# A change to a kernel

A Trainium2 kernel in Tile for eight cores. Each change is traced through the code before it is run; then its result is given, and at the end why.

## The inputs

From the reference program:

~~~python
kernel_name = 'mk_macaron_d1_jaxref_r8_4d0f70'
~~~

The reference program's inputs, by name, type and shape, before any split over the cores:

~~~text
L0_attn_x: bfloat16 [16, 512, 128]
L0_attn_norm_w: bfloat16 [4, 128]
L0_attn_Win: bfloat16 [4, 128, 512]
L0_attn_conv_w: bfloat16 [4, 256, 4]
L0_attn_conv_b: bfloat16 [4, 256]
L0_attn_Wx: bfloat16 [4, 256, 96]
L0_attn_Wdt: bfloat16 [4, 64, 256]
L0_attn_bdt: bfloat16 [4, 256]
L0_attn_A_log: bfloat16 [4, 256, 16]
L0_attn_Dp: bfloat16 [4, 256]
L0_attn_Wblk: bfloat16 [4, 256, 128]
L0_attn_Wout: bfloat16 [128, 128]
L0_attn_bout: bfloat16 [128]
L0_ffn_Ws: bfloat16 [128, 8]
L0_ffn_bs: bfloat16 [8]
L0_ffn_Wg: bfloat16 [8, 128, 344]
L0_ffn_Wu: bfloat16 [8, 128, 344]
L0_ffn_Wd: bfloat16 [8, 344, 128]
~~~

## The kernel

This version passes the check below.

~~~python
import concourse.bass as bass
from concourse import mybir
F32 = mybir.dt.float32
BF = mybir.dt.bfloat16
U32 = mybir.dt.uint32
AF = mybir.ActivationFunctionType
ALU = mybir.AluOpType
ENG = mybir.EngineType
NL = 4
NS = 16
T = 512
SEQ = 2
FCH = [(0, 128), (128, 128), (256, 88)]
NE = 8
EPS = 1e-5
def input_shard_spec():
    return {"L0_attn_x": (("core_a", "core_b", "hbm"), None, None)}
def kernel(tc, ins, outs):
    nc = tc.nc
    out = outs[0]
    I = {k[3:]: v for k, v in ins.items()}
    from contextlib import ExitStack
    with ExitStack() as st:
        cst = st.enter_context(tc.sbuf_pool(name="cst", bufs=1))
        wk = st.enter_context(tc.sbuf_pool(name="wk", bufs=2))
        ps = st.enter_context(tc.psum_pool(name="ps", bufs=1))
        dr = st.enter_context(tc.tile_pool(name="dr", bufs=2, space=bass.MemoryType.DRAM))
        V, S, G, P = nc.vector, nc.scalar, nc.gpsimd, nc.tensor
        def m_tile(name, shape=(128, T), dt=F32):
            return ps.tile(list(shape), dt, name=name, tag="m", bufs=3)
        def db_tile(name, shape=(128, T), dt=F32):
            return ps.tile(list(shape), dt, name=name, tag="db", bufs=3)
        def y_tile(name, shape=(128, T), dt=F32):
            return ps.tile(list(shape), dt, name=name, tag="y", bufs=2)
        xin = cst.tile([128, SEQ, 4, 128], BF, name="xin")
        x_v = I["attn_x"][:, :, :].rearrange("s (p t) d -> s p t d", p=128)
        for s in range(SEQ):
            nc.sync.dma_start(out=xin[:, s], in_=x_v[s])
        Ws = cst.tile([128, NE], BF, name="Ws")
        nc.sync.dma_start(out=Ws[:], in_=I["ffn_Ws"][:, :])
        bsb = cst.tile([128, NE], BF, name="bsb")
        nc.sync.dma_start(out=bsb[:], in_=I["ffn_bs"][:][None, :].to_broadcast([128, NE]))
        Wg = cst.tile([128, NE, 344], BF, name="Wg")
        Wu = cst.tile([128, NE, 344], BF, name="Wu")
        Wd = cst.tile([128, NE, 3, 128], BF, name="Wd")
        wg_v = I["ffn_Wg"][:, :, :].rearrange("e d f -> d e f")
        wu_v = I["ffn_Wu"][:, :, :].rearrange("e d f -> d e f")
        for h in range(4):
            nc.sync.dma_start(out=Wg[:, 2 * h:2 * h + 2], in_=wg_v[:, 2 * h:2 * h + 2])
            nc.sync.dma_start(out=Wu[:, 2 * h:2 * h + 2], in_=wu_v[:, 2 * h:2 * h + 2])
        nc.sync.dma_start(out=Wd[:, :, 0], in_=I["ffn_Wd"][:, 0:128, :].rearrange("e f d -> f e d"))
        nc.sync.dma_start(out=Wd[:, :, 1], in_=I["ffn_Wd"][:, 128:256, :].rearrange("e f d -> f e d"))
        nc.sync.dma_start(out=Wd[0:88, :, 2], in_=I["ffn_Wd"][:, 256:344, :].rearrange("e f d -> f e d"))
        Win = cst.tile([128, NL, 512], BF, name="Win")
        nc.sync.dma_start(out=Win[:], in_=I["attn_Win"][:, :, :].rearrange("l d f -> d l f"))
        vecs = cst.tile([32, 128], BF, name="vecs")
        V.memset(vecs[:], 0.0)
        nc.sync.dma_start(out=vecs[0:4], in_=I["attn_norm_w"][:, :])
        nc.sync.dma_start(out=vecs[4:12], in_=I["attn_conv_b"][:, :].rearrange("l (c p) -> (l c) p", p=128))
        nc.sync.dma_start(out=vecs[12:20], in_=I["attn_Dp"][:, :].rearrange("l (c p) -> (l c) p", p=128))
        nc.sync.dma_start(out=vecs[20:21], in_=I["attn_bout"][:][None, :])
        cw = wk.tile([128, NL, 256, 4], BF, name="cw", tag="D")
        nc.sync.dma_start(out=cw[:], in_=I["attn_conv_w"][:, :, :].rearrange("l c k -> (l c k)")[None, :].to_broadcast([128, NL * 1024]).rearrange("p (l c k) -> p l c k", l=NL, k=4))
        Wx = cst.tile([128, NL, 2, 96], BF, name="Wx")
        nc.sync.dma_start(out=Wx[:], in_=I["attn_Wx"][:, :, :].rearrange("l (c p) f -> p l c f", p=128))
        Wdt = cst.tile([128, NL, 256], BF, name="Wdt")
        V.memset(Wdt[:], 0.0)
        nc.sync.dma_start(out=Wdt[0:64], in_=I["attn_Wdt"][:, :, :].rearrange("l r f -> r l f"))
        nc.sync.dma_start(out=Wdt[96:97], in_=I["attn_bdt"][:, :][None, :, :])
        Alog = cst.tile([128, NL, 2, NS], BF, name="Alog")
        nc.sync.dma_start(out=Alog[:], in_=I["attn_A_log"][:, :, :].rearrange("l (c p) n -> p l c n", p=128))
        Wb = cst.tile([128, NL, 2, 128], BF, name="Wb")
        nc.sync.dma_start(out=Wb[:], in_=I["attn_Wblk"][:, :, :].rearrange("l (c p) f -> p l c f", p=128))
        Wo = cst.tile([128, 128], BF, name="Wo")
        nc.sync.dma_start(out=Wo[:], in_=I["attn_Wout"][:, :])
        onesf = cst.tile([128, 128], F32, name="onesf")
        V.memset(onesf[:], 1.0)
        idf = cst.tile([128, 128], F32, name="idf")
        G.affine_select(idf[:], onesf[:], pattern=[[1, 128]], compare_op=ALU.is_equal, fill=0.0, base=0, channel_multiplier=-1)
        idb = cst.tile([128, 128], BF, name="idb")
        V.tensor_copy(idb[:], idf[:])
        cen = cst.tile([128, 128], F32, name="cen")
        V.tensor_scalar(cen[:], idf[:], -1.0 / 128, None, ALU.add)
        avg = cst.tile([128, 128], BF, name="avg")
        V.memset(avg[:], 1.0 / 128)
        eps = cst.tile([128, 1], F32, name="eps")
        V.memset(eps[:], EPS)
        one1 = cst.tile([128, 1], F32, name="one1")
        V.memset(one1[:], 1.0)
        iot = cst.tile([128, NE], F32, name="iot")
        G.iota(iot[:], pattern=[[1, NE]], base=0, channel_multiplier=0, allow_small_or_imprecise_dtypes=True)
        xd = []
        for s in range(SEQ):
            t = cst.tile([128, T], BF, name=f"xd{s}")
            V.memset(t[:], 0.0)
            V.memset(t[96:97, :], 1.0)
            xd.append(t)
        xnp = []
        for s in range(SEQ):
            t = cst.tile([128, 4 + T], BF, name=f"xnp{s}")
            V.memset(t[:, 0:4], 0.0)
            xnp.append(t)
        hres = [cst.tile([128, T], F32, name=f"h{s}") for s in range(SEQ)]
        x0 = [cst.tile([128, T], F32, name=f"x0{s}") for s in range(SEQ)]
        x1 = [cst.tile([128, T], F32, name=f"x1{s}") for s in range(SEQ)]
        x2 = x0
        mine = [cst.tile([128, 4, 128], BF, name=f"mine{s}") for s in range(SEQ)]
        st.enter_context(tc.manual_schedule(engines={ENG.PE, ENG.Activation, ENG.DVE, ENG.Pool}))
        def perm(ap):
            return ap.rearrange("d (t p) -> d t p", t=4)
        def nat(ap):
            return ap.rearrange("d (p t) -> d t p", t=4)
        def load_x(s):
            pt = m_tile("pt", (128, 4, 128), BF)
            for t in range(4):
                P.transpose(pt[:, t, :], xin[:, s, t, :], idb[:])
            S.activation(x0[s][:], pt[:].rearrange("d t p -> d (t p)"), AF.Copy)
        def layernorm(src, dst, view):
            cp = db_tile("cp")
            P.matmul(cp[:], cen[:], src[:], start=True, stop=True)
            sq = wk.tile([128, T], BF, name="sq")
            S.activation(sq[:], cp[:], AF.Square)
            vp = m_tile("vp")
            P.matmul(vp[:], avg[:], sq[:], start=True, stop=True)
            rs = wk.tile([128, T], F32, name="rs")
            S.activation(rs[:], vp[:], AF.Ln, bias=eps[:])
            S.activation(rs[:], rs[:], AF.Exp, scale=-0.5)
            if view is None:
                V.tensor_tensor(dst, cp[:], rs[:], ALU.mult)
            else:
                V.tensor_tensor(dst, view(cp[:]), view(rs[:]), ALU.mult)
        def router(xn):
            lp = m_tile("lp", (128, 4, NE))
            for t in range(4):
                P.matmul(lp[:, t, :], xn[:, t * 128:t * 128 + 128], Ws[:], start=True, stop=True)
            lg = wk.tile([128, 4, NE], F32, name="lg")
            V.tensor_tensor(lg[:], lp[:], bsb[:, None, :].to_broadcast([128, 4, NE]), ALU.add)
            mx = wk.tile([128, 4, 8], F32, name="mx")
            ix = wk.tile([128, 4, 8], U32, name="ix")
            for t in range(4):
                V.max(mx[:, t, :], lg[:, t, :])
                V.max_index(ix[:, t, :], mx[:, t, :], lg[:, t, :])
            ixf = wk.tile([128, 4, 2], F32, name="ixf")
            V.tensor_copy(ixf[:], ix[:, :, 0:2])
            dd = wk.tile([128, 4], F32, name="dd")
            V.tensor_tensor(dd[:], mx[:, :, 0], mx[:, :, 1], ALU.subtract)
            th = wk.tile([128, 4], F32, name="th")
            S.activation(th[:], dd[:], AF.Tanh, scale=0.5)
            pr = wk.tile([128, 2, 4], F32, name="pr")
            V.tensor_scalar(pr[:, 0, :], th[:], 0.25, 0.25, ALU.mult, ALU.add)
            V.tensor_scalar(pr[:, 1, :], th[:], -0.25, 0.25, ALU.mult, ALU.add)
            c0 = wk.tile([128, 4, NE], F32, name="c0")
            c1 = wk.tile([128, 4, NE], F32, name="c1")
            cb = wk.tile([128, 4, NE], BF, name="cb")
            io = iot[:, None, :].to_broadcast([128, 4, NE])
            for k, c in ((0, c0), (1, c1)):
                V.tensor_tensor(c[:], io, ixf[:, :, k:k + 1].to_broadcast([128, 4, NE]), ALU.is_equal)
                V.tensor_tensor(c[:], c[:], pr[:, k, :, None].to_broadcast([128, 4, NE]), ALU.mult)
            V.tensor_tensor(cb[:], c0[:], c1[:], ALU.add)
            return cb
        def ffn(xn, cb):
            acc = y_tile("acc")
            work = [(e, c) for e in range(NE) for c in range(3)]
            xs = {}
            sg = {}
            up = {}
            hT = {}
            def scale_x(e):
                cp = m_tile("cbp")
                for t in range(4):
                    P.matmul(cp[:, t * 128:t * 128 + 128], cb[:, t, e:e + 1].to_broadcast([128, 128]), idb[:], start=True, stop=True)
                xs[e] = wk.tile([128, T], BF, name="xs", bufs=3)
                V.tensor_tensor(xs[e][:], xn[:], cp[:], ALU.mult)
            def gate(i):
                e, c = work[i]
                f0, fw = FCH[c]
                gp = m_tile("gp")
                P.matmul(gp[0:fw], Wg[:, e, f0:f0 + fw], xn[:], start=True, stop=True)
                sg[i] = wk.tile([128, T], BF, name="sg", bufs=4)
                S.activation(sg[i][0:fw], gp[0:fw], AF.Silu)
                up[i] = db_tile("up")
                P.matmul(up[i][0:fw], Wu[:, e, f0:f0 + fw], xs[e][:], start=True, stop=True)
            def mul(i):
                e, c = work[i]
                f0, fw = FCH[c]
                hT[i] = wk.tile([128, T], BF, name="hT", bufs=5)
                V.tensor_tensor(hT[i][0:fw], sg[i][0:fw], up[i][0:fw], ALU.mult)
            def down(i):
                e, c = work[i]
                f0, fw = FCH[c]
                P.matmul(acc[:], Wd[0:fw, e, c, :], hT[i][0:fw], start=(i == 0), stop=(i == len(work) - 1))
            scale_x(0)
            for i in range(len(work) + 3):
                if i < len(work):
                    if i % 3 == 0 and work[i][0] + 1 < NE:
                        scale_x(work[i][0] + 1)
                    gate(i)
                if 1 <= i < len(work) + 1:
                    mul(i - 1)
                if i >= 3:
                    down(i - 3)
            return acc
        xn1 = [cst.tile([128, T], BF, name=f"xn1{s}") for s in range(SEQ)]
        for s in range(SEQ):
            load_x(s)
        for s in range(SEQ):
            layernorm(x0[s], xn1[s][:], None)
        vp = db_tile("vecp", (128, 32), BF)
        P.transpose(vp[:], vecs[:], idb[0:32, 0:32])
        vec = cst.tile([128, 32], F32, name="vec")
        V.tensor_copy(vec[:], vp[:])
        A = cst.tile([128, NL, 2, NS], F32, name="A")
        S.activation(A[:], Alog[:], AF.Exp)
        G.tensor_scalar(A[:], A[:], -1.0, None, ALU.mult)
        Wn = Win
        Wc = cst.tile([128, NL, 4, 256], BF, name="Wc")
        for l in range(NL):
            G.tensor_tensor(Wn[:, l, :], Win[:, l, :], vec[:, l:l + 1].to_broadcast([128, 512]), ALU.mult)
            for k in range(4):
                G.tensor_tensor(Wc[:, l, k, :], Wn[:, l, 0:256], cw[:, l, :, k], ALU.mult)
        dD = cst.tile([128, NL * 2, 128], BF, name="dD")
        G.affine_select(dD[:], vec[:, 12:20, None].to_broadcast([128, 8, 128]), pattern=[[0, 8], [1, 128]], compare_op=ALU.is_equal, fill=0.0, base=0, channel_multiplier=-1)
        cbs = [router(xn1[s]) for s in range(SEQ)]
        for s in range(SEQ):
            acc = ffn(xn1[s], cbs[s])
            V.tensor_tensor(x1[s][:], x0[s][:], acc[:], ALU.add)
        for s in range(SEQ):
            layernorm(x1[s], nat(hres[s][:]), perm)
        class Job:
            pass
        def pre(s, l):
            j = Job()
            j.s, j.l = s, l
            h = hres[s]
            sq = wk.tile([128, T], BF, name="sq")
            S.activation(sq[:], h[:], AF.Square)
            yield j
            vp = m_tile("vp")
            P.matmul(vp[:], avg[:], sq[:], start=True, stop=True)
            rs = wk.tile([128, T], F32, name="rs")
            S.activation(rs[:], vp[:], AF.Ln, bias=eps[:])
            S.activation(rs[:], rs[:], AF.Exp, scale=-0.5)
            yield j
            xn = xnp[s]
            V.tensor_tensor(xn[:, 4:], h[:], rs[:], ALU.mult)
            yield j
            j.xc = wk.tile([128, 2, T], BF, name="xc")
            j.zs = wk.tile([128, 2, T], BF, name="zs")
            cps = []
            for c in range(2):
                cp = m_tile("cvp")
                for k in range(4):
                    P.matmul(cp[:], Wc[:, l, k, c * 128:c * 128 + 128], xn[:, 1 + k:1 + k + T], start=(k == 0), stop=(k == 3))
                cps.append(cp)
            zp0 = m_tile("zp")
            P.matmul(zp0[:], Wn[:, l, 256:384], xn[:, 4:], start=True, stop=True)
            yield j
            for c in range(2):
                S.activation(j.xc[:, c, :], cps[c][:], AF.Silu, bias=vec[:, 4 + l * 2 + c:5 + l * 2 + c])
            S.activation(j.zs[:, 0, :], zp0[:], AF.Silu)
            zp1 = m_tile("zp")
            P.matmul(zp1[:], Wn[:, l, 384:512], xn[:, 4:], start=True, stop=True)
            S.activation(j.zs[:, 1, :], zp1[:], AF.Silu)
            yield j
            xp = m_tile("xp")
            for c in range(2):
                P.matmul(xp[0:64], Wx[:, l, c, 0:64], j.xc[:, c, :], start=(c == 0), stop=(c == 1))
            cp = m_tile("cp2")
            for c in range(2):
                P.matmul(cp[0:16], Wx[:, l, c, 80:96], j.xc[:, c, :], start=(c == 0), stop=(c == 1))
            bp = m_tile("bp", (128, 4, NS))
            for t in range(4):
                for c in range(2):
                    P.matmul(bp[:, t, :], j.xc[:, c, t * 128:t * 128 + 128], Wx[:, l, c, 64:80], start=(c == 0), stop=(c == 1))
            S.activation(xd[s][0:64], xp[0:64], AF.Copy)
            Csb = wk.tile([16, T], BF, name="Csb")
            S.activation(Csb[:], cp[0:16], AF.Copy)
            Bt = wk.tile([128, 4, NS], BF, name="Bt")
            S.activation(Bt[:], bp[:], AF.Copy)
            yield j
            cd = dr.tile([NS, T], BF, name="cd")
            nc.sync.dma_start(out=cd[:], in_=Csb[:])
            j.C = wk.tile([128, NS, T], BF, name="Cbc")
            nc.sync.dma_start(out=j.C[:], in_=cd[:].rearrange("n t -> (n t)")[None, :].to_broadcast([128, NS * T]).rearrange("p (n t) -> p n t", n=NS))
            dps = []
            for c in range(2):
                dp = m_tile("dp")
                P.matmul(dp[:], Wdt[0:97, l, c * 128:c * 128 + 128], xd[s][0:97], start=True, stop=True)
                dps.append(dp)
            yield j
            vm = wk.tile([128, 2, T], F32, name="vm", bufs=1)
            for c in range(2):
                V.tensor_scalar(vm[:, c, :], dps[c][:], 40.0, None, ALU.min)
            yield j
            S.activation(vm[:], vm[:], AF.Exp)
            S.activation(vm[:], vm[:], AF.Ln, bias=one1[:])
            yield j
            j.dl = wk.tile([128, 2, T], BF, name="dl")
            for c in range(2):
                V.tensor_tensor(j.dl[:, c, :], dps[c][:], vm[:, c, :], ALU.max)
            du = wk.tile([128, 2, T], BF, name="du")
            V.tensor_tensor(du[:], j.dl[:], j.xc[:], ALU.mult)
            yield j
            j.duT = wk.tile([128, 4, 256], BF, name="duT")
            tp = m_tile("tp", (128, 4, 256), BF)
            for t in range(4):
                for c in range(2):
                    P.transpose(tp[:, t, c * 128:c * 128 + 128], du[:, c, t * 128:t * 128 + 128], idb[:])
            yield j
            S.activation(j.duT[:], tp[:], AF.Copy)
            j.D = wk.tile([128, 4, NS, 128], BF, name="D")
            for t in range(4):
                G.affine_select(j.D[:, t], Bt[:, t, :, None].to_broadcast([128, NS, 128]), pattern=[[0, NS], [1, 128]], compare_op=ALU.is_equal, fill=0.0, base=0, channel_multiplier=-1)
                yield j
        def main(j, side, every_n, on_dve):
            s, l = j.s, j.l
            items = [(c, n) for c in range(2) for n in range(NS)]
            N = len(items)
            da, db, hh, hc = {}, {}, {}, {}
            yp = {}
            LA, LAG = 2, 4
            j.yz = wk.tile([128, 2, T], BF, name="yz")
            def prep(i):
                c, n = items[i]
                db[i] = db_tile("db")
                for t in range(4):
                    P.matmul(db[i][:, t * 128:t * 128 + 128], j.duT[:, t, c * 128:c * 128 + 128], j.D[:, t, n, :], start=True, stop=True)
                da[i] = wk.tile([128, T], BF, name="da", bufs=4)
                S.activation(da[i][:], j.dl[:, c, :], AF.Exp, scale=A[:, l, c, n:n + 1])
            def scan(i):
                c, n = items[i]
                hh[i] = wk.tile([128, T], BF, name="hh", bufs=5)
                V.tensor_tensor_scan(hh[i][:], da[i][:], db[i][:], 0.0, ALU.mult, ALU.add)
                hc[i] = wk.tile([128, T], BF, name="hc", bufs=6)
            def cmul(i):
                c, n = items[i]
                eng = V if on_dve(i) else G
                eng.tensor_tensor(hc[i][:], hh[i][:], j.C[:, n, :], ALU.mult)
            def acc(i):
                c, n = items[i]
                if n == 0:
                    yp[c] = y_tile("yp")
                    P.matmul(yp[c][:], dD[:, l * 2 + c, :], j.xc[:, c, :], start=True, stop=False)
                P.matmul(yp[c][:], idb[:], hc[i][:], start=False, stop=(n == NS - 1))
            def fin(c):
                V.tensor_tensor(j.yz[:, c, :], yp[c][:], j.zs[:, c, :], ALU.mult)
            prep(0)
            prep(1)
            for i in range(N + LAG):
                if i + LA < N:
                    prep(i + LA)
                if i < N:
                    scan(i)
                    if not on_dve(i):
                        cmul(i)
                if 1 <= i <= N and on_dve(i - 1):
                    cmul(i - 1)
                if i >= LAG:
                    acc(i - LAG)
                if i == NS + LAG + 1:
                    fin(0)
                if i < N:
                    for _ in range(every_n):
                        next(side, None)
            fin(1)
        def post(j):
            s, l = j.s, j.l
            op = m_tile("op")
            for c in range(2):
                P.matmul(op[:], Wb[:, l, c, :], j.yz[:, c, :], start=(c == 0), stop=(c == 1))
            yield
            V.tensor_tensor(hres[s][:], hres[s][:], op[:], ALU.add)
            yield
        jobs = {}
        def side(s, l, prev):
            if prev is not None:
                yield from post(prev)
            if l < NL:
                for j in pre(s, l):
                    jobs[s, l] = j
                    yield
        for _ in side(0, 0, None):
            pass
        order = [(s, l) for l in range(NL) for s in range(SEQ)]
        on_dve = lambda i: i % 5 == 4
        for k, (s, l) in enumerate(order):
            prev = jobs[order[k - 1]] if k > 0 else None
            nx = order[k + 1] if k + 1 < len(order) else None
            sd = side(nx[0], nx[1], prev) if nx else side(0, NL, prev)
            main(jobs[s, l], sd, 1, on_dve)
            for _ in sd:
                pass
        for _ in post(jobs[1, NL - 1]):
            pass
        xn2 = xn1
        for s in range(SEQ):
            hb = wk.tile([128, T], BF, name="hb", bufs=1)
            V.tensor_copy(hb[:], hres[s][:])
            op = m_tile("op")
            P.matmul(op[:], Wo[:], hb[:], start=True, stop=True)
            V.scalar_tensor_tensor(perm(x2[s][:]), nat(op[:]), vec[:, 20:21], perm(x1[s][:]), ALU.add, ALU.add)
        for s in range(SEQ):
            layernorm(x2[s], xn2[s][:], None)
        cbs = [router(xn2[s]) for s in range(SEQ)]
        out_v = out[:, :, :].rearrange("(r s) (p t) d -> s p r (t d)", s=SEQ, p=128)
        for s in range(SEQ):
            acc = ffn(xn2[s], cbs[s])
            x3 = wk.tile([128, T], F32, name="x3", bufs=1)
            V.tensor_tensor(x3[:], x2[s][:], acc[:], ALU.add)
            fp = m_tile("fp", (128, 4, 128))
            for t in range(4):
                P.transpose(fp[:, t, :], x3[:, t * 128:t * 128 + 128], idf[:])
            V.tensor_copy(mine[s][:], fp[:])
            ev = wk.tile([128, 8, 512], BF, name="ev", tag="Cbc")
            with tc.collective(replica_groups=[list(range(8))], shared_outs=[ev[:]], sems=1) as cc:
                (recv,) = cc.sems
                cc.remote_dma_broadcast_einops(ev[:], mine[s][:].rearrange("p t d -> p (t d)"), remote_sem=recv, repeat="R p f -> S p R f")
                cc.wait_inc(recv, 16, acquire=[ev[:]])
            nc.sync.dma_start(out=out_v[s], in_=ev[:])
~~~

## The check

Each version is built for the chip and then run in the instruction-level simulator with its race detector on. The run must end, and the outputs must be finite and agree with the reference within bounds. A version can fail by a data race, a semaphore race, a deadlock, NaN or inf, wrong values, a read of memory that it has not written, or a refusal by the build. The simulator fills memory that was never written with NaN and refuses most reads of bytes that still belong to an earlier tile. Tile gives a tile its slot at its first write; tiles of one tag take their slots in the order in which the code first writes them, while other ready work may be reordered; a deadlock over slots is found when the kernel is built.

## Change 1, to the kernel above

~~~diff
--- before.py
+++ after.py
@@ -123,6 +123,7 @@
             vp = m_tile("vp")
             P.matmul(vp[:], avg[:], sq[:], start=True, stop=True)
             rs = wk.tile([128, T], F32, name="rs")
+            S.preload_act_table_set("natural_log_exp_and_others")
             S.activation(rs[:], vp[:], AF.Ln, bias=eps[:])
             S.activation(rs[:], rs[:], AF.Exp, scale=-0.5)
             if view is None:
@@ -238,6 +239,7 @@
             vp = m_tile("vp")
             P.matmul(vp[:], avg[:], sq[:], start=True, stop=True)
             rs = wk.tile([128, T], F32, name="rs")
+            S.preload_act_table_set("natural_log_exp_and_others")
             S.activation(rs[:], vp[:], AF.Ln, bias=eps[:])
             S.activation(rs[:], rs[:], AF.Exp, scale=-0.5)
             yield j
@@ -292,6 +294,7 @@
             for c in range(2):
                 V.tensor_scalar(vm[:, c, :], dps[c][:], 40.0, None, ALU.min)
             yield j
+            S.preload_act_table_set("natural_log_exp_and_others")
             S.activation(vm[:], vm[:], AF.Exp)
             S.activation(vm[:], vm[:], AF.Ln, bias=one1[:])
             yield j
@@ -318,18 +321,20 @@
             N = len(items)
             da, db, hh, hc = {}, {}, {}, {}
             yp = {}
-            LA, LAG = 2, 4
+            LP, LE, LAG = 2, 8, 8
             j.yz = wk.tile([128, 2, T], BF, name="yz")
             def prep(i):
                 c, n = items[i]
                 db[i] = db_tile("db")
                 for t in range(4):
                     P.matmul(db[i][:, t * 128:t * 128 + 128], j.duT[:, t, c * 128:c * 128 + 128], j.D[:, t, n, :], start=True, stop=True)
-                da[i] = wk.tile([128, T], BF, name="da", bufs=4)
+            def expo(i):
+                c, n = items[i]
+                da[i] = wk.tile([128, T], BF, name="da", bufs=10)
                 S.activation(da[i][:], j.dl[:, c, :], AF.Exp, scale=A[:, l, c, n:n + 1])
             def scan(i):
                 c, n = items[i]
-                hh[i] = wk.tile([128, T], BF, name="hh", bufs=5)
+                hh[i] = wk.tile([128, T], BF, name="hh", bufs=10)
                 V.tensor_tensor_scan(hh[i][:], da[i][:], db[i][:], 0.0, ALU.mult, ALU.add)
                 hc[i] = wk.tile([128, T], BF, name="hc", bufs=6)
             def cmul(i):
@@ -344,11 +349,15 @@
                 P.matmul(yp[c][:], idb[:], hc[i][:], start=False, stop=(n == NS - 1))
             def fin(c):
                 V.tensor_tensor(j.yz[:, c, :], yp[c][:], j.zs[:, c, :], ALU.mult)
-            prep(0)
-            prep(1)
+            for i in range(LP):
+                prep(i)
+            for i in range(LE):
+                expo(i)
             for i in range(N + LAG):
-                if i + LA < N:
-                    prep(i + LA)
+                if i + LP < N:
+                    prep(i + LP)
+                if i + LE < N:
+                    expo(i + LE)
                 if i < N:
                     scan(i)
                     if not on_dve(i):
~~~

### Trace

1. The diff, hunk by hunk.
 - `layernorm`, `pre` before `Ln`, and `pre` before the `vm` `Exp`: each gains `S.preload_act_table_set("natural_log_exp_and_others")` on the ScalarE queue, with no tile operand.
 - `LA, LAG = 2, 4` becomes `LP, LE, LAG = 2, 8, 8`.
 - `prep` loses the `da` half. The new `expo` writes `da[i]`, tag "da" going from 4 to 10 bufs.
 - Tag "hh" goes from 5 to 10 bufs. Tag "hc" stays at `bufs=6`.
 - The prologue becomes `prep(0..1)` and `expo(0..7)`. The loop calls `prep(i + LP)` and `expo(i + LE)`.
 - `acc(i - LAG)`, the bound `N + LAG` and the test `i == NS + LAG + 1` keep their text but now use 8.

2. Preloads. They name a set and touch no buffer. The Trainium skill (ScalarE: Activation LUTs) says this set holds both exp and ln, and those are the functions that follow each call. Loads are still placed before activations that need other sets, such as `Silu`. No data hazard appears.

3. Index coverage. `prep` runs for 0, 1, then `i + 2` for i = 0..29, which gives 0..31. `expo` runs for 0..7, then `i + 8` for i = 0..23, also 0..31. `acc` runs for i = 8..39, which gives 0..31. `fin(0)` runs at i = 25, and `acc(15)` runs at i = 23, so `yp[0]` is complete. `yp[1]` starts at i = 24 in the second "y" slot. Each `da[i]` is written before `scan(i)` under the same key. This closes.

4. Space. "da" grows by 6 × 1024 bytes and "hh" by 5 × 1024, so the total needs adding up.
 - `cst`: weights `Wg`, `Wu`, `Wd`, `Win` 21248; `Wx`, `Wdt`, `Wb`, `Alog`, `Wo` 6144; `xin` 2048; `Wc`, `dD` 10240; `hres`, `x0`, `x1` 12288; `mine`, `xn1`, `xd` 6144; `xnp` 2112; `onesf`, `idf`, `cen`, `idb`, `avg` 2048; `vecs`, `vec`, `A` 896; the small ones 160. Sum 63328.
 - `wk`: "D" and "Cbc" 65536; `sq`, `rs` 6144; router tiles 1664; `xs`, `sg`, `hT` 12288; `xc`, `zs` 8192; `Csb`, `Bt` 2304; `vm`, `dl`, `du`, `duT`, `yz` 20480; `da`, `hh`, `hc` 26624; `hb`, `x3` 3072. Sum 146304.
 - The total is 209632 bytes. The Trainium skill (SBUF) gives about 208 KiB usable, so about 3,200 remain. It fits, narrowly.

5. "da" and "db" slots. `expo(i + 8)` needs `da[i-2]` to be free. Its reader `scan(i-2)` stands two iterations earlier. `prep(i + 2)` needs `db[i-1]` to be free, which `scan(i-1)` releases one iteration earlier. Neither waits on later code by itself.

6. "hh" slots. `scan(i)` needs `hh[i-10]`, which `cmul(i-10)` reads and which is written earlier in the code. The dependence on Pool and DVE progress with `cmul` stays, so the next tag matters.

7. "hc" slots. `hc[i]` is first written in `cmul(i)`, and its last reader is `acc(i)`, now 8 iterations later with only 6 slots. Is a write ever queued ahead of the work that frees its slot? With `on_dve = i % 5 == 4`, the Pool `cmul(i)` is at iteration i and the DVE `cmul(i-1)` comes after `scan(i)` at iteration i. The first writes therefore go 0, 1, 2, 3, 5, 4, 6, 7, 8, 10, 9, 11 and so on.
 - Writes 1 to 6 fill the slots with `hc[0..5]`.
 - `hc[6]` (Pool, i = 6) needs `acc(0)`, at i = 8 on PE.
 - `hc[7]` needs `acc(1)` at i = 9, and `hc[8]` needs `acc(2)` at i = 10.
 - `hc[10]`, the tenth write, needs `acc(3)` at i = 11.
 - `hc[9]`, the eleventh, on DVE at i = 10, needs `acc(4)` at i = 12.

8. Does a Pool wait alone make a cycle? For `cmul(6)`, PE must pass `prep(10)` before `acc(0)`. `prep(10)` takes the slot of `db[7]`, freed by `scan(7)`. DVE reaches `scan(7)` without needing `hc[6]`; `cmul(4)` already has its slot. So Pool stands still for a while and is then released. The same holds for `hc[7]` (`prep(11)`, `scan(8)`) and for `hc[8]` (`prep(12)`, `scan(9)`). For `hc[10]`, `prep(13)` needs `scan(10)`, which stands before `cmul(9)` on DVE. These waits all resolve.

9. Does the DVE wait at `cmul(9)` resolve? Its slot needs `acc(4)`, issued on PE at i = 12 behind `prep(14)`, which is first in that iteration. `prep(14)` writes `db[14]`. The "db" tag has `bufs=3`, held by `db[11]`, `db[12]` and `db[13]`, so it needs `scan(11)`. On DVE, `scan(11)` is at i = 11, behind `cmul(9)` of i = 10. The loop is: `cmul(9)` on DVE waits for `acc(4)`; `acc(4)` stands behind `prep(14)` on PE; `prep(14)` waits for `scan(11)`; `scan(11)` stands behind `cmul(9)`.

10. Could reordering open it? `st.enter_context(tc.manual_schedule(engines={ENG.PE, ENG.Activation, ENG.DVE, ENG.Pool}))` holds PE and DVE to the written order, so `acc(4)` may not pass `prep(14)` and `scan(11)` may not pass `cmul(9)`. Could `hc[9]` take a slot ahead of `hc[10]`? Tiles of one tag are first written in code order, and `cmul(10)` is written before `cmul(9)`. Neither way out is open.

11. Is the old text free of this? With lag 4, `hc[9]` as eleventh write still needs `acc(4)`, but that ran at i = 8, before i = 10. The longer lag against six slots is what makes the loop.

12. Side work. For the first job, step 10 puts the `tp` transposes on PE. They need `du`, written on DVE at step 9, ahead of `cmul(9)`, so no extra block arises there and none is needed.

13. Weighing. The preloads, the indices and the space sum raise no fault. The slot cycle at i = 10 to 12 of the very first `main` call depends on no timing: each edge is either queue order or a slot count. It is met before any output exists, and a slot cycle is found when the kernel is built. The forecast is a deadlock over the "hc" and "db" slots.

Verdict before the run: it deadlocks (chance of passing: 4 in 100).

### Result

The version deadlocked.

~~~text
concourse.bass_interp.DeadlockException: Deadlock detected!
Tile db_1218 (needed by I-1219, InstMatmult from kernel.py::330) is waiting for a slot of tag 'db' (without tag= or offset=, a tile's tag is its name) of pool 'ps' (bufs=3); all of that tag's slots are held by db_1164, db_1180, db_1203.
Tile hc_1173 (needed by I-1191, InstTensorTensor from kernel.py::343) is waiting for a slot of tag 'hc' (without tag= or offset=, a tile's tag is its name) of pool 'wk' (bufs=6); all of that tag's slots are held by hc_1075, hc_1091, hc_1123, hc_1142, hc_1156, hc_1189.
Tile da_1236 (needed by I-1237, InstActivation from kernel.py::334) is waiting for a slot of tag 'da' (without tag= or offset=, a tile's tag is its name) of pool 'wk' (bufs=10); all of that tag's slots are held by da_1046, da_1071, da_1087, da_1119, da_1138, da_1152, da_1169, da_1185, da_1208, da_1223.
If the tiles on a line above must be live at the same time, raise bufs= for their tag or give some of them another tag.
Core 0, ins I-1211, InstTensorScalarPtr from kernel.py::338 deadlocked waiting for instruction I-1191, InstTensorTensor from kernel.py::343 to start in instruction I-1211
Core 0, ins I-1213, InstTensorTensor from kernel.py::343 deadlocked waiting for instruction I-1211, InstTensorScalarPtr from kernel.py::338 to complete in instruction I-1213
Core 0, ins I-1213, InstTensorTensor from kernel.py::343 deadlocked waiting for instruction I-1191, InstTensorTensor from kernel.py::343 to start in instruction I-1213
Core 0, ins I-1217, InstTensorScalarAffineSelect from kernel.py::316 deadlocked waiting for instruction I-1213, InstTensorTensor from kernel.py::343 to start in instruction I-1217
Core 0, ins I-1220, InstMatmult from kernel.py::330 deadlocked waiting for instruction I-1219, InstMatmult from kernel.py::330 to start in instruction I-1220
Core 0, ins I-1221, InstMatmult from kernel.py::330 deadlocked waiting for instruction I-1219, InstMatmult from kernel.py::330 to start in instruction I-1221
[cut]
~~~

## Trying a fix

Step 9 found this loop: `hc_1173`, wanted by I-1191, meets six held "hc" slots, while `db_1218`, wanted by I-1219, meets three held "db" slots. `LAG` of 8 set it off. Eight slots let `cmul(9)` need only `acc(2)`, behind `prep(12)` and `scan(9)`; ten would overrun SBUF.

~~~diff
--- before.py
+++ after.py
@@ -337,5 +337,5 @@
                 hh[i] = wk.tile([128, T], BF, name="hh", bufs=10)
                 V.tensor_tensor_scan(hh[i][:], da[i][:], db[i][:], 0.0, ALU.mult, ALU.add)
-                hc[i] = wk.tile([128, T], BF, name="hc", bufs=6)
+                hc[i] = wk.tile([128, T], BF, name="hc", bufs=8)
             def cmul(i):
                 c, n = items[i]
~~~

At iteration i, either `cmul` needs at most `acc(i-8)`. PE reaches it after `prep(i+2)`, which needs `scan(i-1)`, already ahead on DVE, so no loop closes. Two slots add 2048 bytes: 211680 of about 208 KiB, leaving about 1,200. Values are untouched. The remaining risks are unseen SBUF reservations and a fault in the preloads or later jobs that the deadlock hid; both look small. Chance of passing: 87 in 100.

The patched version passed the check.

The run confirms that eight "hc" slots let the build order the whole kernel and that the values stay within bounds; the patched version was not run on a chip. It does not measure the about 1,200 bytes left. The patch cures the fault for the check and gives up 2048 bytes of SBUF, no part of the change.

## Why change 1 failed

The rule comes from the code and the message: a first write must not wait for a reader queued behind work that needs, directly or through other queues, an instruction standing behind that write on the write's own queue.

At iteration i, a "hc" write with six slots needs at most the release by `acc(i-6)`. The old lag of 4 had put that reader at iteration i - 2, already ahead of the write on every path. The lag of 8 puts it at iteration i + 2, behind `prep(i+4)`, which needs `scan(i+1)`. On DVE that scan stands behind the `cmul(i-1)` of iteration i, so the loop closes at the DVE write; a Pool write at the same place only waits.

On a chip. The build stops while the instructions are being ordered, so no program exists and nothing reaches a chip.

The trace in hindsight. Step 9 decided it, resting on step 7's write order 8, 10, 9 and step 10's fixed queues. Step 8's conclusion is borne out as well: the build got past those earlier Pool waits. Step 11's contrast with the old lag also holds. The space total in step 4 recounts correctly, and it decides how many "hc" slots can be added while "hh" keeps its 10: the patched version adds two and stays inside it.

To carry over. When a change lengthens the lag between a tile's write and its last reader, or takes slots away, under a manual schedule, list the tag's first writes in code order, find the reader that frees each slot, and follow what stands ahead of that reader on its own queue back to the writer's queue. It is a deadlock where that path arrives behind the write, and only a wait where it arrives ahead of it.
